# A change to a kernel

A Trainium2 kernel in raw Bass. Each change is traced through the code before it is run; then its result is given, and at the end why.

## The inputs

The reference program's inputs, by name, type and shape:

~~~text
L0_attn_hidden_states: float32 [2, 512, 512]
L0_attn_in_proj_w: float32 [18560, 512]
L0_attn_conv_w: float32 [10240, 1, 4]
L0_attn_conv_b: float32 [10240]
L0_attn_dt_bias: float32 [128]
L0_attn_A_log: float32 [128]
L0_attn_D: float32 [128]
L0_attn_norm_weight: float32 [8192]
L0_attn_out_proj_w: float32 [512, 8192]
L0_ffn_W: float32 [512, 512]
L0_ffn_b: float32 [512]
L0_ffn_A: float32 [64, 512]
L0_ffn_B: float32 [512, 64]
L0_ffn_gate_w: float32 [4, 512]
L0_ffn_gate_b: float32 [4]
~~~

## The kernel

This version passes the check below. Parts that the changes do not touch are left out, as marked.

~~~python
from contextlib import ExitStack
import numpy as np
import concourse.bass as bass
from concourse import mybir
F32 = mybir.dt.float32
F32R = mybir.dt.float32r
ALU = mybir.AluOpType
ACT = mybir.ActivationFunctionType
AXX = mybir.AxisListType.X
P = 128
NB, L, HID = 2, 512, 512
HEADS, HD, STATE, GROUPS, TAPS = 128, 64, 128, 8, 4
INTER = HEADS * HD
GN = GROUPS * STATE
KT = HID // P
NJ = L // P
NS = NJ - 1
STEPS = INTER // P
PER_GROUP = STEPS // GROUPS
EPS = 1e-5
RANKS = (8, 16, 32, 64)
MAXR = RANKS[-1]
NR = len(RANKS)
AG = MAXR + NR
UNITS = 2 * GROUPS + STEPS
# ... lines 26 to 34 stand in the diff
PRO_DVE_ABS = PRO_DVE_XT + 2
PRO_DVE_AG = PRO_DVE_ABS + 2
PRO_DVE_SC = PRO_DVE_AG + 4
PRO_DVE_CS = PRO_DVE_SC + 15
PRO_DVE_DTT = PRO_DVE_CS + 1
PRO_DVE_UM = PRO_DVE_DTT + 16
# ... lines 41 to 47 stand in the diff
        def sb(name, shape, dt=F32):
            return ctx.enter_context(nc.sbuf_tensor(name, shape, dt))
        def sem(name):
            return ctx.enter_context(nc.semaphore(name))
        cs_dram = nc.dram_tensor("cs_rows", [NB, HEADS, L], F32, kind="Internal").ap()
        ec_dram = nc.dram_tensor("ec_rows", [NB, HEADS, L], F32, kind="Internal").ap()
        ident = sb("ident", [P, P])
        causal = sb("causal", [P, P])
        ones = sb("ones", [P, 1])
        chunked = sb("chunked", [P, L])
        par_sb = sb("par_sb", [P, UNITS, NPAR])
        hp = sb("hp", [P, 2])
        nA = sb("nA", [P, 2])
        w_b_sb = sb("w_b_sb", [MAXR, HID])
# ... lines 62 to 69 stand in the diff
        cs_tok = sb("cs_tok", [P, NB, NJ, HEADS])
        dt_tok = sb("dt_tok", [P, NB, NJ, HEADS])
        dd_tok = sb("dd_tok", [P, NB, NS, HEADS])
        cd_bc = sb("cd_bc", [P, NB, NS - 1, HEADS])
        acc = sb("acc", [P, NB, NJ, HID])
        raw = sb("raw", [P, 2, 2 * KT * P])
        wh = sb("wh", [P, 2, 2 * KT * P], F32R)
        wl = sb("wl", [P, 2, 2 * KT * P], F32R)
# ... lines 78 to 83 left out
        cv = sb("cv", [P, 2, L])
        h2 = sb("h2", [P, 2, L])
        xt = sb("xt", [P, NJ, P])
        xd = sb("xd", [P, NS, P])
        S = sb("S", [P, NS, P])
        yo = sb("yo", [P, NS * P])
        tg = sb("tg", [P, L])
        sg = sb("sg", [P, 2, L])
# ... lines 92 to 98 stand in the diff
        gflat = gt[:, :, :].rearrange("p g c -> p (g c)")
        xn = gflat[:, 0:NJ * HID].rearrange("p (j d) -> p j d", j=NJ)
# ... lines 101 to 108 stand in the diff
        rstd = sb("rstd", [P, NJ])
        ag = sb("ag", [P, NJ, AG])
        sc = sb("sc", [P, NJ, NR])
        smax = sb("smax", [P, NJ])
        eq = sb("eq", [P, NJ, NR])
        ex = sb("ex", [P, NJ, NR])
        se = sb("se", [P, NJ])
        rse = sb("rse", [P, NJ])
        pr = sb("pr", [P, NJ, NR])
        psel = sb("psel", [P, NJ])
        rpsel = sb("rpsel", [P, NJ])
        msk = sb("msk", [P, NR, NJ])
# ... lines 121 to 133 stand in the diff
        ld_cs = [sem(f"ld_cs{i}") for i in range(2)]
        ld_ec = [sem(f"ld_ec{i}") for i in range(2)]
        st_cs, st_out = sem("st_cs"), sem("st_out")
        pv, pa, pp, pe_ = sem("pro_dve"), sem("pro_act"), sem("pro_pool"), sem("pro_pe")
        a_tap, a_th, a_tg, a_rl, a_ex, a_s1, a_xh, a_sq, a_wh, a_wn, a_woh, a_bt = (sem(n) for n in (
            "a_tap", "a_th", "a_tg", "a_rl", "a_ex", "a_s1", "a_xh", "a_sq", "a_wh", "a_wn", "a_woh", "a_bt"))
        p_wl, p_wol, p_xl, p_sqa, p_rr = (sem(n) for n in ("p_wl", "p_wol", "p_xl", "p_sqa", "p_rr"))
        v_tap, v_h2, v_x, v_xd, v_m, v_s, v_y1, v_off, v_add, v_xg, v_sg, v_g, v_ms, v_acc = (sem(n) for n in (
            "v_tap", "v_h2", "v_x", "v_xd", "v_m", "v_s", "v_y1", "v_off", "v_add", "v_xg", "v_sg", "v_g", "v_ms",
            "v_acc"))
        t_b, t_c, t_gm, t_bt, t_hs, t_g, t_t, t_st, t_d, t_off, t_out, t_ss = (sem(n) for n in (
            "t_b", "t_c", "t_gm", "t_bt", "t_hs", "t_g", "t_t", "t_st", "t_d", "t_off", "t_out", "t_ss"))
        def did(n, per=1, k=None):
            return n * per + (CR + (per if k is None else k))
        def landed(n):
            return 16 * (n // 2 + 1)
        def squares(b, m):
            return CR + (b * STEPS + m + 1) - (b * STEPS + m) // PER_GROUP - 1
        def start(eng, sems):
            for s in sems:
                eng.sem_inc(s, CR)
        def has(m):
            return 0 <= m < STEPS
        def chunk(c):
            return slice(P * c, P * (c + 1))
# ... lines 159 to 166 stand in the diff
            sp.dma_start(b_row[:, :], b_ffn.unsqueeze(0).broadcast_to([P, HID])).then_inc(ld_const, 16)
            sp.dma_start(bg_row[:, :], b_gate.unsqueeze(0).broadcast_to([P, NR])).then_inc(ld_const, 16)
            def load_pair(n, src):
# ... lines 170 to 182 stand in the diff
                sp.dma_start(ec_dram[b], ecT).then_inc(st_cs, 16)
                sp.wait_ge(st_cs, b * 32 + 32)
                for m in range(-2, STEPS):
                    n = b * STEPS + m
                    if has(m + 2):
                        load_pair(b * LOADS + GROUPS + m + 2, w_step[m + 2])
                    if has(m):
                        sp.wait_ge(p_wol, did(n - 2))
                        sp.dma_start(raw_o[:, m % 2, :], w_out[m]).then_inc(ld_rawo[m % 2], 16)
                    if has(m + 1):
                        sp.wait_ge(a_ex, did(n - 1))
                        sp.dma_start(cs_row[:, (m + 1) % 2, :, :].rearrange("p h l -> p (h l)"),
                                     cs_dram[b:b + 1, 2 * m + 2:2 * m + 4, :].rearrange("a h l -> a (h l)")
                                     .broadcast_to([P, 2 * L])).then_inc(ld_cs[(m + 1) % 2], 16)
                    if has(m):
                        sp.wait_ge(v_off, did(n - 2))
                        for h in range(2):
                            sp.dma_start(ec_row[HD * h:HD * (h + 1), m % 2, :],
                                         ec_dram[b, 2 * m + h:2 * m + h + 1, P:L].broadcast_to([HD, NS * P])) \
                                .then_inc(ld_ec[m % 2], 16)
                sp.wait_ge(v_acc, did(b * GROUPS + (GROUPS - 1), NJ))
                sp.dma_start(out[b].rearrange("(j p) d -> p j d", p=P), acc[:, b, :, :]).then_inc(st_out, 16)
            sp.wait_ge(st_out, NB * 16)
        @block.scalar
# ... lines 207 to 213 stand in the diff
            def last_tap(un, u, src):
                act.wait_ge(v_h2, did(un - 2))
                act.activation(cv[:, u, :], src[:, :], ACT.Identity, bias=par_sb[:, un % UNITS, TAPS:TAPS + 1],
                               scale=par_sb[:, un % UNITS, TAPS - 1:TAPS]).then_inc(a_tap, 1)
            def tanh_conv(un, u, dst):
                act.wait_ge(v_tap, did(un, 3))
                act.activation(dst[:, :], cv[:, u, :], ACT.Tanh, scale=0.5).then_inc(a_th, 1)
            def rises(b, m, h):
                for j in range(NJ):
                    e = act.activation(mt[:, m % 2, h, chunk(j)], cs_row[:, m % 2, h, chunk(j)], ACT.Relu,
# ... lines 224 to 239 stand in the diff
                act.activation(ex[:, :, :], sc[:, :, :], ACT.Exp).then_inc(pa, 1)
                act.wait_ge(pv, b * PRO_DVE + PRO_DVE_CS)
                act.activation(ecT, csT, ACT.Exp).then_inc(pa, 1)
                for c in range(NS):
# ... lines 244 to 278 stand in the diff
                        act.wait_ge(v_xg, did(n - 2))
                        act.wait_ge(t_out, did(n - 4))
                        act.activation(xh[:, u, :], xg[:, u, :], ACT.Copy).then_inc(a_xh, 1)
                        if (m - 2) % PER_GROUP == 0:
# ... lines 283 to 290 stand in the diff
                        rises(b, m, 0)
                        act.wait_ge(t_hs, did(n))
                        last_tap(un, u, bh)
                    if has(m - 1):
                        act.wait_ge(t_st, did(n - 1))
                        act.wait_ge(t_off, did(n - 2))
                        act.activation(S[:, 0, :], bt[:, 0:P], ACT.Copy).then_inc(a_s1, 1)
                    if has(m):
# ... lines 299 to 301 left out
                        act.activation(mt[:, u], mt[:, u], ACT.Exp, scale=-1.0).then_inc(a_ex, 1)
                    if has(m - 1):
                        act.wait_ge(ld_rawo[1 - u], landed(n - 1))
                        act.activation(raw_o[:, 1 - u, :], raw_o[:, 1 - u, :], ACT.Identity,
                                       scale=par_sb[:, 2 * GROUPS + m - 1, 6:7]).then_inc(a_wn, 1)
                    if has(m):
                        act.wait_ge(t_g, did(n))
                        act.wait_ge(v_sg, did(n - 1))
                        act.activation(tg[:, :], bg[:, :], ACT.Tanh, scale=0.5).then_inc(a_tg, 1)
                    if has(m - 1):
                        act.wait_ge(a_wn, did(n - 1))
                        act.wait_ge(t_out, did(n - 3))
                        act.activation(woh[:, 1 - u, :], raw_o[:, 1 - u, :], ACT.Copy).then_inc(a_woh, 1)
                    if has(m + 2):
                        if m >= 0:
                            act.wait_ge(t_g, did(n))
                        else:
                            act.wait_ge(t_c, did(b * GROUPS + GROUPS + m))
                        split_hi(b * LOADS + GROUPS + m + 2)
        @block.gpsimd
        def _(pool):
            start(pool, (p_wl, p_wol, p_xl, p_sqa, p_rr))
            pool.memset(ident[:, :], 0.0).then_inc(const_ok, 1)
            pool.memset(causal[:, :], 0.25).then_inc(const_ok, 1)
# ... lines 326 to 342 stand in the diff
                pool.wait_ge(a_wh, did(n))
                for part in pieces(2 * KT * P):
                    e = pool.tensor_tensor(wl[:, n % 2, part], raw[:, n % 2, part], wh[:, n % 2, part].bitcast(F32),
                                           ALU.subtract)
                e.then_inc(p_wl, 1)
            def rms(g):
                pool.wait_ge(v_ms, did(g))
                pool.tensor_tensor(rr[:, :], ms[:, :], minus_half[:, :], ALU.pow).then_inc(p_rr, 1)
# ... lines 351 to 368 stand in the diff
                        rms((n - 2) // PER_GROUP - 1)
                    if has(m - 2):
                        pool.wait_ge(a_xh, did(n - 2))
                        for part in pieces(L):
                            e = pool.tensor_tensor(xl[:, u, part], xg[:, u, part], xh[:, u, part].bitcast(F32),
                                                   ALU.subtract)
                        e.then_inc(p_xl, 1)
                        if (m - 2) % PER_GROUP:
# ... lines 377 to 383 stand in the diff
                        for part in pieces(HID):
                            e = pool.tensor_tensor(wol[:, 1 - u, part], raw_o[:, 1 - u, part],
                                                   woh[:, 1 - u, part].bitcast(F32), ALU.subtract)
                        e.then_inc(p_wol, 1)
                    if has(m + 2):
                        split_lo(b * LOADS + GROUPS + m + 2)
                rms(b * GROUPS + (GROUPS - 1))
        @block.tensor
        def _(pe):
            start(pe, (t_b, t_c, t_gm, t_bt, t_hs, t_g, t_t, t_st, t_d, t_off, t_out, t_ss))
            pe.wait_ge(const_ok, CONST)
            def three(dst, lhs, rhs, stop=True):
                pairs = [(lhs[a], rhs[c]) for a, c in ((0, 0), (0, 1), (1, 0))]
                for n, (a, c) in enumerate(pairs):
                    for k in range(KT):
                        mm = pe.matmul(dst, a(k), c(k), start=(n == 0 and k == 0),
                                       stop=(stop and n == 2 and k == KT - 1))
# ... lines 401 to 410 stand in the diff
                for j in range(NJ):
                    for k in range(KT):
                        mm = pe.transpose(bo[j][:, chunk(k)], xn[:, j, chunk(k)], ident[:, :])
                mm.then_inc(pe_, 1)
                pe.wait_ge(pv, b * PRO_DVE + PRO_DVE_XT)
# ... lines 416 to 444 stand in the diff
                        for j in range(NJ):
# ... lines 446 to 486 stand in the diff
                        pe.wait_ge(v_x, did(n - 1))
                        if m == 1:
                            pe.wait_ge(a_bt, did(b * GROUPS + (GROUPS - 1)))
                        for c in range(NS):
                            mm = pe.matmul(bt[:, chunk(c)], btok[:, g, c, :], xd[:, c, :], start=True, stop=True)
                        mm.then_inc(t_st, 1)
# ... lines 493 to 496 left out
                        for j in range(NJ):
                            for h in range(2):
                                mm = pe.matmul(by[HD * h:HD * (h + 1), chunk(j)], xt[:, j, HD * h:HD * (h + 1)],
                                               mt[:, 1 - u, h, chunk(j)], start=True, stop=True)
                        mm.then_inc(t_d, 1)
# ... lines 502 to 509 stand in the diff
                            mm = pe.matmul(bt[:, chunk(c)], S[:, c, :], ct[:, g, chunk(c + 1)], start=True, stop=True)
                        mm.then_inc(t_off, 1)
                    if has(m - 2):
                        first = (m - 2) % PER_GROUP == 0
                        pe.wait_ge(p_xl, did(n - 2))
                        pe.wait_ge(p_wol, did(n - 2))
                        if m == 2:
                            pe.wait_ge(a_bt, did(b * GROUPS + (GROUPS - 1)))
                            pe.wait_ge(v_g, did(b * GROUPS + (GROUPS - 1)))
                        for j in range(NJ):
                            if first and m > 2:
                                pe.wait_ge(v_acc, did((n - 2) // PER_GROUP - 1, NJ, j + 1))
                            for k, (a, c) in enumerate(((xh, woh), (xh, wol), (xl, woh))):
                                mm = pe.matmul(bo[j][:, :], a[:, u, chunk(j)], c[:, u, :], start=(first and k == 0),
                                               stop=False, skip_group_check=True)
                        mm.then_inc(t_out, 1)
                    if has(m):
                        pe.wait_ge(v_h2, did(un))
                        pe.wait_ge(v_off, did(n - 1))
                        for j in range(NJ):
                            mm = pe.transpose(bt[:, chunk(j)], h2[:, u, chunk(j)], ident[:, :])
                        mm.then_inc(t_t, 1)
                    if has(m - 2) and (m - 2) % PER_GROUP == PER_GROUP - 1:
                        pe.wait_ge(p_sqa, squares(b, m - 2))
                        pe.wait_ge(v_xg, did(min(n - 1, b * STEPS + STEPS - 1)))
                        for j in range(NJ):
                            mm = pe.matmul(by[:, j:j + 1], sqa[:, chunk(j)], ones[:, 0:1], start=True, stop=True)
                        mm.then_inc(t_ss, 1)
# ... lines 538 to 544 stand in the diff
                else:
                    dve.wait_ge(v_tap, did(un, 3, k - 1))
                dve.scalar_tensor_tensor(out=cv[:, u, k:], in0=src[:, 0:L - k],
                                         scalar=par_sb[:, un % UNITS, TAPS - 1 - k:TAPS - k], in1=cv[:, u, k:],
                                         op0=ALU.mult, op1=ALU.add).then_inc(v_tap, 1)
            def silu_conv(un, u, src, dst):
                dve.wait_ge(a_th, did(un))
                dve.scalar_tensor_tensor(out=dst, in0=src[:, :], scalar=1.0, in1=cv[:, u, :],
                                         op0=ALU.add, op1=ALU.mult).then_inc(v_h2, 1)
# ... lines 554 to 557 left out
            def add_group(b, g):
                dve.wait_ge(p_rr, did(g))
                dve.wait_ge(t_out, did(g * PER_GROUP + (PER_GROUP - 1)))
                for j in range(NJ):
                    dve.scalar_tensor_tensor(out=acc[:, b, j, :], in0=bo[j][:, :], scalar=rr[:, j:j + 1],
                                             in1=acc[:, b, j, :], op0=ALU.mult, op1=ALU.add).then_inc(v_acc, 1)
            def next_state(b, i, c):
                for h in range(2):
                    cols = slice(HD * h, HD * (h + 1))
                    dve.scalar_tensor_tensor(out=S[:, c, cols], in0=S[:, c - 1, cols],
                                             scalar=cd_bc[:, b, c - 1, 2 * i + h:2 * i + h + 1],
                                             in1=bt[:, P * c + HD * h:P * c + HD * (h + 1)],
                                             op0=ALU.mult, op1=ALU.add).then_inc(v_s, 1)
            def prologue(b):
                done = [0]
                def tick(ins):
                    done[0] += 1
                    ins.then_inc(pv, 1)
# ... lines 576 to 582 stand in the diff
                for j in range(NJ):
                    tick(dve.bn_aggr(mv[:, j, :], stats[:, j, :]))
                dve.wait_ge(pv, b * PRO_DVE + done[0])
                link(dve.tensor_scalar(ve[:, :], mv[:, :, 1], EPS, None, ALU.add))
                assert done[0] == PRO_DVE_VAR
                dve.wait_ge(pp, b * PRO_POOL + POOL_RSTD)
                dve.wait_ge(v_m, did(b * STEPS - 1))
                for j in range(NJ):
                    link(dve.tensor_scalar(xn[:, j, :], acc[:, b, j, :], mv[:, j, 0:1], rstd[:, j:j + 1],
                                           ALU.subtract, ALU.mult))
# ... lines 593 to 601 stand in the diff
                dve.wait_ge(p_xl, did(b * STEPS - 1))
                dve.wait_ge(t_ss, did(b * GROUPS - 1))
                link(dve.tensor_scalar(dv, bg[:, :], hp[:, 0:1], None, ALU.add))
                link(dve.scalar_tensor_tensor(out=dab, in0=dv, scalar=-1.0, in1=dv, op0=ALU.mult, op1=ALU.max))
                assert done[0] == PRO_DVE_ABS
                link(dve.tensor_scalar(dm, dv, 0.0, None, ALU.max))
                dve.wait_ge(pe_, b * PRO_PE + PE_AG)
                link(dve.tensor_copy(ag[:, :, :].rearrange("p j c -> p (j c)"), bh[:, 0:NJ * AG]))
# ... lines 610 to 617 left out
                dve.wait_ge(pa, b * PRO_ACT + ACT_DE)
# ... lines 619 to 633 left out
                dve.wait_ge(pa, b * PRO_ACT + ACT_EX)
# ... lines 635 to 650 left out
                dve.wait_ge(pa, b * PRO_ACT + ACT_DEC)
                dve.wait_ge(t_off, did(b * STEPS - 1))
                link(dve.scalar_tensor_tensor(out=dtd, in0=dec, scalar=0.25, in1=dtT[:, 0:NS * P], op0=ALU.mult,
                                              op1=ALU.mult))
                assert done[0] == PRO_DVE_DTD
                dve.wait_ge(pe_, b * PRO_PE + PE_UT)
                link(dve.tensor_copy(uT, by[0:MAXR, :]))
                assert done[0] == PRO_DVE_UT
            for b in range(NB):
                prologue(b)
                for g in range(GROUPS + 1):
# ... lines 662 to 682 stand in the diff
                    n, un, u = b * STEPS + m, b * UNITS + 2 * GROUPS + m, m % 2
                    ended = (n - 2) // PER_GROUP - 1 if m - 2 >= PER_GROUP and (m - 2) % PER_GROUP == 0 else None
                    if ended is not None:
                        mean_square(ended)
                    heads = slice(2 * m - 2, 2 * m)
                    if has(m - 1):
                        dve.wait_ge(t_t, did(n - 1))
                        dve.wait_ge(t_st, did(n - 2))
                        if m == 1:
                            dve.wait_ge(pa, b * PRO_ACT + ACT_TABD)
                        dve.tensor_tensor(xd[:, :, :].rearrange("p j (h c) -> p j h c", h=2),
                                          bt[:, 0:NS * P].rearrange("p (j h c) -> p j h c", j=NS, h=2),
                                          dd_tok[:, b, :, heads].unsqueeze(3).broadcast_to([P, NS, 2, HD]),
                                          ALU.mult).then_inc(v_xd, 1)
                        dve.wait_ge(t_d, did(n - 2))
                        dve.tensor_tensor(xt[:, :, :].rearrange("p j (h c) -> p j h c", h=2),
                                          bt[:, :].rearrange("p (j h c) -> p j h c", j=NJ, h=2),
                                          dt_tok[:, b, :, heads].unsqueeze(3).broadcast_to([P, NJ, 2, HD]),
                                          ALU.mult).then_inc(v_x, 1)
# ... lines 702 to 709 left out
                    if has(m - 1):
                        dve.wait_ge(v_s, did(n - 1, 4, 2))
                        next_state(b, m - 1, 2)
                        dve.wait_ge(t_d, did(n - 1))
                        dve.scalar_tensor_tensor(out=by[:, :], in0=h2[:, 1 - u, :],
                                                 scalar=par_sb[:, 2 * GROUPS + m - 1, 5:6], in1=by[:, :],
                                                 op0=ALU.mult, op1=ALU.add).then_inc(v_y1, 1)
                    if ended is not None:
                        add_group(b, ended)
                    if has(m):
# ... lines 720 to 722 left out
                        dve.scalar_tensor_tensor(out=sg[:, u, :], in0=tg[:, :], scalar=1.0, in1=bg[:, :],
                                                 op0=ALU.add, op1=ALU.mult).then_inc(v_sg, 1)
                    if has(m - 1):
                        dve.wait_ge(t_off, did(n - 1))
                        dve.wait_ge(ld_ec[1 - u], 2 * landed(n - 1))
                        dve.tensor_tensor(yo[:, :], bt[:, 0:NS * P], ec_row[:, 1 - u, :], ALU.mult).then_inc(v_off, 1)
                        dve.wait_ge(v_off, did(n - 1))
                        dve.wait_ge(v_y1, did(n - 1))
                        dve.tensor_tensor(by[:, P:], by[:, P:], yo[:, :], ALU.add).then_inc(v_add, 1)
                        dve.wait_ge(v_add, did(n - 1))
                        dve.wait_ge(p_xl, did(n - 3))
                        dve.wait_ge(a_sq, did(n - 3))
                        dve.tensor_tensor(xg[:, 1 - u, :], by[:, :], sg[:, 1 - u, :], ALU.mult).then_inc(v_xg, 1)
                    if has(m):
                        dve.wait_ge(a_ex, did(n))
                        dve.wait_ge(v_g, did(b * GROUPS + min(m, GROUPS - 1)))
                        dve.tensor_tensor(mt[:, u], mt[:, u],
                                          gt[:, m % GROUPS, :].unsqueeze(1).broadcast_to([P, 2, L]),
                                          ALU.mult).then_inc(v_m, 1)
# ... lines 742 to 745 left out
def kernel(**inputs):
# ... lines 747 to 765 left out
    given = dict(
# ... lines 767 to 771 left out
        w_ffn=at["ffn_W"].T.reshape(KT, P, HID).transpose(1, 0, 2).reshape(P, -1),
# ... lines 773 to 785 left out
~~~

## The check

Each version is built for the chip and then run in the instruction-level simulator with its race detector on. The run must end, and the outputs must be finite and agree with the reference within bounds. A version can fail by a data race, a semaphore race, a deadlock, NaN or inf, wrong values, a read of memory that it has not written, or a refusal by the build. The simulator fills memory that was never written with NaN and refuses most reads of bytes that still belong to an earlier tile.

## Change 1, to the kernel above

~~~diff
--- before.py
+++ after.py
@@ -26,9 +26,9 @@
 LOADS = GROUPS + STEPS
 NPAR = 7
 SERIES = [1.0 / (2 * k + 1) for k in range(8)]
-(ACT_XT, ACT_DT, ACT_AG, ACT_FFN, ACT_DE, ACT_EX, ACT_E, ACT_DEC, ACT_TAB, ACT_TABD), PRO_ACT = range(1, 11), 10
+(ACT_DT, ACT_AG, ACT_FFN, ACT_XT, ACT_DE, ACT_EX, ACT_E, ACT_DEC, ACT_TAB, ACT_TABD), PRO_ACT = range(1, 11), 10
 (POOL_RSTD, POOL_DT, POOL_AG, POOL_FFN, POOL_ACC), PRO_POOL = range(1, 6), 5
-(PE_XT, PE_DT, PE_AG, PE_FFN, PE_UT, PE_CS, PE_TABD, PE_LORA), PRO_PE = range(1, 9), 8
+(PE_XT, PE_DT, PE_AG, PE_FFN, PE_UT, PE_LORA, PE_CS, PE_TABD), PRO_PE = range(1, 9), 8
 PRO_DVE_VAR = 2 * NJ + 1
 PRO_DVE_XN = PRO_DVE_VAR + NJ
 PRO_DVE_XT = PRO_DVE_XN + NJ
@@ -41,7 +41,7 @@
 PRO_DVE_DTD = PRO_DVE_UM + 1
 PRO_DVE_UT = PRO_DVE_DTD + 1
 PRO_DVE = PRO_DVE_UT + NJ
-CONST = 9
+CONST, SCALED = 6, 3
 CR = 4
 def mixer_kernel(nc, x, w_step, w_bc, w_dt, w_out, par, headpar, w_ffn, w_ag, w_b, b_ffn, b_gate, out):
     with ExitStack() as ctx:
@@ -62,8 +62,8 @@
         b_row = sb("b_row", [P, HID])
         bg_row = sb("bg_row", [P, NR])
         minus_half = sb("minus_half", [P, NJ])
-        xTh = sb("xTh", [P, KT, L], F32R)
-        xTl = sb("xTl", [P, KT, L], F32R)
+        xTh = sb("xTh", [P, NB, KT, L], F32R)
+        xTl = sb("xTl", [P, NB, KT, L], F32R)
         gt = sb("gt", [P, GROUPS, L])
         ct = sb("ct", [P, GROUPS, L])
         btok = sb("btok", [P, GROUPS, NS, P])
@@ -92,7 +92,7 @@
         xg = sb("xg", [P, 2, L])
         xh = sb("xh", [P, 2, L], F32R)
         xl = sb("xl", [P, 2, L], F32R)
-        sq = sb("sq", [P, 2, L])
+        sq = sb("sq", [P, L])
         sqa = sb("sqa", [P, L])
         ms = sb("ms", [P, NJ])
         rr = sb("rr", [P, NJ])
@@ -101,8 +101,8 @@
         um = gflat[:, 6 * L:6 * L + NJ * MAXR].rearrange("p (j c) -> p j c", j=NJ)
         uT = gflat[0:MAXR, 7 * L:8 * L]
         raw_f = mt[:, :, :, :].rearrange("p a b c -> p (a b c)")
-        whf = wh[:, :, :].rearrange("p a c -> p (a c)")
-        wlf = wl[:, :, :].rearrange("p a c -> p (a c)")
+        whf = [xTh[:, 1 - b].rearrange("p k t -> p (k t)") for b in range(NB)]
+        wlf = [xTl[:, 1 - b].rearrange("p k t -> p (k t)") for b in range(NB)]
         stats = sb("stats", [P, NJ, 6])
         mv = sb("mv", [P, NJ, 2])
         ve = sb("ve", [P, NJ])
@@ -121,13 +121,14 @@
         seen = sb("seen", [P, NR, NJ])
         dv, dm, dab, de = (cs_row[:, a, c, :] for a in range(2) for c in range(2))
         dz, dw, dh, dden = sg[:, 0], sg[:, 1], tg[:, :], xg[:, 0]
-        dtT, csT, ecT = xg[:, 1], sq[:, 0], sq[:, 1]
+        dtT, csT, ecT = xg[:, 1], sq[:, :], tg[:, :]
         dec, dtd = yo[:, :], S[:, :, :].rearrange("p c k -> p (c k)")
         def bank(name):
             return ctx.enter_context(nc.psum_tensor(name, [P, L], F32))
         bo = [bank(f"bo{j}") for j in range(NJ)]
         bh, bg, bt, by = bank("bh"), bank("bg"), bank("bt"), bank("by")
-        ld_const, const_ok = sem("ld_const"), sem("const_ok")
+        bank_b, bank_c = (bh, bt), (bg, by)
+        ld_const, const_ok, scaled = sem("ld_const"), sem("const_ok"), sem("scaled")
         ld_x, ld_pw = sem("ld_x"), sem("ld_pw")
         ld_raw = [sem(f"ld_raw{i}") for i in range(2)]
         ld_rawo = [sem(f"ld_rawo{i}") for i in range(2)]
@@ -159,8 +160,9 @@
         block = ctx.enter_context(nc.Block())
         @block.sync
         def _(sp):
-            sp.dma_start(acc[:, :, :, :].rearrange("p b j d -> p (b j) d"),
-                         x.rearrange("b (j p) d -> p (b j) d", p=P)).then_inc(ld_x, 16)
+            def load_x(b):
+                sp.dma_start(acc[:, b], x[b].rearrange("(j p) d -> p j d", p=P)).then_inc(ld_x, 16)
+            load_x(0)
             sp.dma_start(par_sb[:, :, :], par).then_inc(ld_const, 16)
             sp.dma_start(hp[:, :], headpar).then_inc(ld_const, 16)
             sp.dma_start(w_b_sb[:, :], w_b).then_inc(ld_const, 16)
@@ -170,13 +172,15 @@
                 sp.wait_ge(p_wl, did(n - 2))
                 sp.dma_start(raw[:, n % 2, :], src).then_inc(ld_raw[n % 2], 16)
             for b in range(NB):
-                sp.wait_ge(t_d, did(b * STEPS - 1))
-                sp.dma_start(raw_f, w_ffn).then_inc(ld_pw, 16)
                 sp.wait_ge(p_wol, did(b * STEPS - 1))
                 sp.dma_start(raw_o[:, 0, :], w_dt).then_inc(ld_pw, 16)
                 sp.dma_start(raw_o[:, 1, 0:KT * AG], w_ag).then_inc(ld_pw, 16)
+                sp.wait_ge(t_d, did(b * STEPS - 1))
+                sp.dma_start(raw_f, w_ffn).then_inc(ld_pw, 16)
                 for g in range(GROUPS):
                     load_pair(b * LOADS + g, w_bc[g])
+                    if b == 0 and g == 1:
+                        load_x(1)
                 sp.wait_ge(pv, b * PRO_DVE + PRO_DVE_CS)
                 sp.dma_start(cs_dram[b], csT).then_inc(st_cs, 16)
                 sp.wait_ge(pa, b * PRO_ACT + ACT_E)
@@ -207,7 +211,7 @@
         def _(act):
             start(act, (a_tap, a_th, a_tg, a_rl, a_ex, a_s1, a_xh, a_sq, a_wh, a_wn, a_woh, a_bt))
             act.wait_ge(ld_const, 80)
-            act.activation(nA[:, 0:1], hp[:, 1:2], ACT.Exp).then_inc(const_ok, 1)
+            act.activation(nA[:, 0:1], hp[:, 1:2], ACT.Exp).then_inc(scaled, 1)
             def split_hi(n):
                 act.wait_ge(ld_raw[n % 2], landed(n))
                 act.activation(wh[:, n % 2, :], raw[:, n % 2, :], ACT.Copy).then_inc(a_wh, 1)
@@ -224,16 +228,17 @@
                                        bias=cs_tok[:, b, j, 2 * m + h:2 * m + h + 1], scale=-1.0)
                 e.then_inc(a_rl, 1)
             for b in range(NB):
-                act.wait_ge(pe_, b * PRO_PE + PE_XT)
-                for j in range(NJ):
-                    e = act.activation(xTh[:, :, chunk(j)], bo[j][:, :].rearrange("p (k t) -> p k t", k=KT), ACT.Copy)
-                e.then_inc(pa, 1)
                 act.wait_ge(ld_pw, b * 48 + 48)
-                act.wait_ge(t_g, did(b * STEPS - 1))
                 act.wait_ge(t_out, did(b * STEPS - 1))
                 act.activation(woh[:, 0, :], raw_o[:, 0, :], ACT.Copy).then_inc(pa, 1)
                 act.activation(woh[:, 1, 0:KT * AG], raw_o[:, 1, 0:KT * AG], ACT.Copy).then_inc(pa, 1)
-                act.activation(whf, raw_f, ACT.Copy).then_inc(pa, 1)
+                act.activation(whf[b], raw_f, ACT.Copy).then_inc(pa, 1)
+                for g in range(2):
+                    split_hi(b * LOADS + g)
+                act.wait_ge(pe_, b * PRO_PE + PE_XT)
+                for j in range(NJ):
+                    e = act.activation(xTh[:, b, :, chunk(j)], bo[j][:, :].rearrange("p (k t) -> p k t", k=KT), ACT.Copy)
+                e.then_inc(pa, 1)
                 act.wait_ge(pv, b * PRO_DVE + PRO_DVE_ABS)
                 act.activation(de, dab, ACT.Exp, scale=-1.0).then_inc(pa, 1)
                 act.wait_ge(pv, b * PRO_DVE + PRO_DVE_SC)
@@ -244,35 +249,32 @@
                     e = act.activation(dec[:, chunk(c)], csT[:, chunk(c)], ACT.Exp, scale=-1.0,
                                        bias=csT[:, P * c + P - 1:P * c + P])
                 e.then_inc(pa, 1)
-                for g in range(-1, GROUPS + 1):
-                    if g + 1 < GROUPS:
-                        if g >= 1:
-                            act.wait_ge(t_c, did(b * GROUPS + g - 1))
-                        else:
-                            act.wait_ge(pe_, b * PRO_PE + PE_FFN)
+                for g in range(GROUPS + 1):
+                    if g < GROUPS:
+                        act.wait_ge(t_b, did(b * GROUPS + g))
+                        last_tap(b * UNITS + 2 * g, 0, bank_b[g % 2])
+                        act.wait_ge(t_c, did(b * GROUPS + g))
+                        last_tap(b * UNITS + 2 * g + 1, 1, bank_c[g % 2])
+                    if 1 <= g < GROUPS - 1:
+                        act.wait_ge(t_c, did(b * GROUPS + g - 1))
                         split_hi(b * LOADS + g + 1)
-                    if 0 <= g < GROUPS:
-                        act.wait_ge(t_b, did(b * GROUPS + g))
-                        last_tap(b * UNITS + 2 * g, 0, bh)
-                        act.wait_ge(t_c, did(b * GROUPS + g))
-                        last_tap(b * UNITS + 2 * g + 1, 1, bg)
-                    if g == 1:
-                        act.wait_ge(pe_, b * PRO_PE + PE_CS)
-                        act.activation(cs_tok[:, b], bt[:, :].rearrange("p (j h) -> p j h", j=NJ), ACT.Copy)
-                        act.activation(dt_tok[:, b], by[:, :].rearrange("p (j h) -> p j h", j=NJ), ACT.Copy) \
-                            .then_inc(pa, 1)
-                    if g == 2:
-                        act.wait_ge(pe_, b * PRO_PE + PE_TABD)
-                        act.activation(dd_tok[:, b], bt[:, 0:NS * P].rearrange("p (j h) -> p j h", j=NS), ACT.Copy)
-                        act.activation(cd_bc[:, b], by[:, 0:(NS - 1) * P].rearrange("p (j h) -> p j h", j=NS - 1),
-                                       ACT.Copy).then_inc(pa, 1)
+                    if g < GROUPS:
+                        tanh_conv(b * UNITS + 2 * g, 0, bank_b[g % 2])
+                        tanh_conv(b * UNITS + 2 * g + 1, 1, bank_c[g % 2])
                     if g >= 1:
                         act.wait_ge(t_bt, did(b * GROUPS + g - 1))
-                        act.activation(btok[:, g - 1], bo[2 * (g % 2) + 1][:, 0:NS * P]
-                                       .rearrange("p (c k) -> p c k", c=NS), ACT.Copy).then_inc(a_bt, 1)
-                    if 0 <= g < GROUPS:
-                        tanh_conv(b * UNITS + 2 * g, 0, bh)
-                        tanh_conv(b * UNITS + 2 * g + 1, 1, bg)
+                        act.activation(btok[:, g - 1], bo[3][:, 0:NS * P].rearrange("p (c k) -> p c k", c=NS),
+                                       ACT.Copy).then_inc(a_bt, 1)
+                    if g == 4:
+                        act.wait_ge(pe_, b * PRO_PE + PE_CS)
+                        act.activation(cs_tok[:, b], bo[0][:, :].rearrange("p (j h) -> p j h", j=NJ), ACT.Copy)
+                        act.activation(dt_tok[:, b], bo[1][:, :].rearrange("p (j h) -> p j h", j=NJ), ACT.Copy) \
+                            .then_inc(pa, 1)
+                    if g == 5:
+                        act.wait_ge(pe_, b * PRO_PE + PE_TABD)
+                        act.activation(dd_tok[:, b], bo[0][:, 0:NS * P].rearrange("p (j h) -> p j h", j=NS), ACT.Copy)
+                        act.activation(cd_bc[:, b], bo[1][:, 0:(NS - 1) * P].rearrange("p (j h) -> p j h", j=NS - 1),
+                                       ACT.Copy).then_inc(pa, 1)
                 for m in range(-2, STEPS + 2):
                     n, un, u = b * STEPS + m, b * UNITS + 2 * GROUPS + m, m % 2
                     if has(m - 2):
@@ -283,8 +285,8 @@
                             act.wait_ge(t_ss, did((n - 2) // PER_GROUP - 1))
                             act.activation(sqa[:, :], xg[:, u, :], ACT.Square).then_inc(a_sq, 1)
                         else:
-                            act.wait_ge(p_sqa, squares(b, m - 4))
-                            act.activation(sq[:, u, :], xg[:, u, :], ACT.Square).then_inc(a_sq, 1)
+                            act.wait_ge(p_sqa, squares(b, m - 3))
+                            act.activation(sq[:, :], xg[:, u, :], ACT.Square).then_inc(a_sq, 1)
                     if has(m):
                         act.wait_ge(ld_cs[u], landed(n))
                         act.wait_ge(t_d, did(n - 2))
@@ -326,17 +328,17 @@
             pool.memset(ones[:, :], 1.0).then_inc(const_ok, 1)
             pool.memset(minus_half[:, :], -0.5).then_inc(const_ok, 1)
             pool.memset(chunked[:, :], 1.0).then_inc(const_ok, 1)
-            pool.wait_ge(const_ok, 6)
+            pool.wait_ge(const_ok, 5)
             pool.affine_select(out=ident[:, :], in_=ident[:, :], compare_op=ALU.not_equal, fill=1.0, base=0,
                                pattern=[[-1, P]], channel_multiplier=1)
             pool.affine_select(out=causal[:, :], in_=causal[:, :], compare_op=ALU.is_ge, fill=0.0, base=0,
                                pattern=[[1, P]], channel_multiplier=-1)
             pool.memset(chunked[:, :].rearrange("p (j c) -> p j c", j=NJ)[:, :, 0:1], 0.0).then_inc(const_ok, 1)
-            pool.tensor_scalar(nA[:, 1:2], nA[:, 0:1], -1.0, 1.0, ALU.mult, ALU.mult).then_inc(const_ok, 1)
-            pool.wait_ge(ld_const, 80)
-            pool.tensor_scalar(par_sb[:, :, 5:6], par_sb[:, :, 5:6], 0.5, 1.0, ALU.mult, ALU.mult) \
-                .then_inc(const_ok, 1)
-            pool.wait_ge(const_ok, CONST)
+            def scale_consts():
+                pool.wait_ge(scaled, 1)
+                pool.tensor_scalar(nA[:, 1:2], nA[:, 0:1], -1.0, 1.0, ALU.mult, ALU.mult).then_inc(scaled, 1)
+                pool.tensor_scalar(par_sb[:, :, 5:6], par_sb[:, :, 5:6], 0.5, 1.0, ALU.mult, ALU.mult) \
+                    .then_inc(scaled, 1)
             def pieces(width):
                 return [slice(c, c + 256) for c in range(0, width, 256)]
             def split_lo(n):
@@ -351,18 +353,22 @@
             for b in range(NB):
                 pool.wait_ge(pv, b * PRO_DVE + PRO_DVE_VAR)
                 pool.tensor_tensor(rstd[:, :], ve[:, :], minus_half[:, :], ALU.pow).then_inc(pp, 1)
+                if b == 0:
+                    pool.wait_ge(ld_const, 80)
+                    scale_consts()
                 pool.wait_ge(pa, b * PRO_ACT + ACT_FFN)
                 pool.tensor_tensor(wol[:, 0, :], raw_o[:, 0, :], woh[:, 0, :].bitcast(F32), ALU.subtract) \
                     .then_inc(pp, 1)
                 pool.tensor_tensor(wol[:, 1, 0:KT * AG], raw_o[:, 1, 0:KT * AG],
                                    woh[:, 1, 0:KT * AG].bitcast(F32), ALU.subtract).then_inc(pp, 1)
-                pool.tensor_tensor(wlf, raw_f, whf.bitcast(F32), ALU.subtract).then_inc(pp, 1)
-                pool.wait_ge(pv, b * PRO_DVE + PRO_DVE_XN)
-                for j in range(NJ):
-                    e = pool.tensor_tensor(acc[:, b, j, :], acc[:, b, j, :], b_row[:, :], ALU.add)
-                e.then_inc(pp, 1)
+                pool.tensor_tensor(wlf[b], raw_f, whf[b].bitcast(F32), ALU.subtract).then_inc(pp, 1)
                 for g in range(GROUPS):
                     split_lo(b * LOADS + g)
+                    if g == 1:
+                        pool.wait_ge(pv, b * PRO_DVE + PRO_DVE_XN)
+                        for j in range(NJ):
+                            e = pool.tensor_tensor(acc[:, b, j, :], acc[:, b, j, :], b_row[:, :], ALU.add)
+                        e.then_inc(pp, 1)
                 for m in range(-2, STEPS + 2):
                     n, u = b * STEPS + m, m % 2
                     if m - 2 >= PER_GROUP and (m - 2) % PER_GROUP == 0:
@@ -377,7 +383,7 @@
                             pool.wait_ge(a_sq, did(n - 2))
                             pool.wait_ge(p_sqa, squares(b, m - 3))
                             for part in pieces(L):
-                                e = pool.tensor_tensor(sqa[:, part], sqa[:, part], sq[:, u, part], ALU.add)
+                                e = pool.tensor_tensor(sqa[:, part], sqa[:, part], sq[:, part], ALU.add)
                             e.then_inc(p_sqa, 1)
                     if has(m - 1):
                         pool.wait_ge(a_woh, did(n - 1))
@@ -401,10 +407,10 @@
                 return mm
             def weights(w, u, kind):
                 return lambda k: w[:, u, (kind * KT + k) * P:(kind * KT + k + 1) * P]
-            def tokens(t, j=None):
-                return lambda k: t[:, k, :] if j is None else t[:, k, chunk(j)]
-            def project(dst, u, kind):
-                return three(dst[:, :], (weights(wh, u, kind), weights(wl, u, kind)), (tokens(xTh), tokens(xTl)))
+            def tokens(t, b, j=None):
+                return lambda k: t[:, b, k, :] if j is None else t[:, b, k, chunk(j)]
+            def project(dst, b, u, kind):
+                return three(dst[:, :], (weights(wh, u, kind), weights(wl, u, kind)), (tokens(xTh, b), tokens(xTl, b)))
             for b in range(NB):
                 pe.wait_ge(v_acc, did(b * GROUPS - 1, NJ))
                 pe.wait_ge(pv, b * PRO_DVE + PRO_DVE_XN)
@@ -416,29 +422,33 @@
                 pe.wait_ge(pp, b * PRO_POOL + POOL_DT)
                 pe.wait_ge(v_sg, did(b * STEPS - 1))
                 three(bg[:, :], tuple((lambda k, w=w: w[:, 0, chunk(k)]) for w in (woh, wol)),
-                      (tokens(xTh), tokens(xTl))).then_inc(pe_, 1)
+                      (tokens(xTh, b), tokens(xTl, b))).then_inc(pe_, 1)
                 pe.wait_ge(pp, b * PRO_POOL + POOL_AG)
                 pe.wait_ge(v_h2, did(b * UNITS - 1))
                 for j in range(NJ):
-                    mm = three(bh[:, AG * j:AG * (j + 1)], (tokens(xTh, j), tokens(xTl, j)),
+                    mm = three(bh[:, AG * j:AG * (j + 1)], (tokens(xTh, b, j), tokens(xTl, b, j)),
                                tuple((lambda k, w=w: w[:, 1, AG * k:AG * (k + 1)]) for w in (woh, wol)))
                 mm.then_inc(pe_, 1)
                 pe.wait_ge(pp, b * PRO_POOL + POOL_FFN)
                 for j in range(NJ):
-                    mm = three(bo[j][:, :], (tokens(xTh, j), tokens(xTl, j)),
-                               tuple((lambda k, w=w: w[:, HID * k:HID * (k + 1)]) for w in (whf, wlf)), stop=False)
+                    mm = three(bo[j][:, :], (tokens(xTh, b, j), tokens(xTl, b, j)),
+                               tuple((lambda k, w=w: w[:, HID * k:HID * (k + 1)]) for w in (whf[b], wlf[b])), stop=False)
                 mm.then_inc(pe_, 1)
                 for g in range(GROUPS + 1):
                     if g < GROUPS:
                         pe.wait_ge(p_wl, did(b * LOADS + g))
-                        if g >= 1:
-                            pe.wait_ge(v_h2, did(b * UNITS + 2 * g - 2))
+                        if g == 0:
+                            pe.wait_ge(pv, b * PRO_DVE + PRO_DVE_AG)
+                        elif g == 1:
+                            pe.wait_ge(v_off, did(b * STEPS - 1))
                         else:
-                            pe.wait_ge(pv, b * PRO_DVE + PRO_DVE_AG)
-                        project(bh, g % 2, 0).then_inc(t_b, 1)
-                        if g >= 1:
-                            pe.wait_ge(v_h2, did(b * UNITS + 2 * g - 1))
-                        project(bg, g % 2, 1).then_inc(t_c, 1)
+                            pe.wait_ge(v_h2, did(b * UNITS + 2 * g - 4))
+                        project(bank_b[g % 2], b, g % 2, 0).then_inc(t_b, 1)
+                        if g == 1:
+                            pe.wait_ge(pv, b * PRO_DVE + PRO_DVE_UT)
+                        elif g >= 2:
+                            pe.wait_ge(v_h2, did(b * UNITS + 2 * g - 3))
+                        project(bank_c[g % 2], b, g % 2, 1).then_inc(t_c, 1)
                     if g == 0:
                         pe.wait_ge(pv, b * PRO_DVE + PRO_DVE_UM)
                         pe.wait_ge(v_ms, did(b * GROUPS - 1))
@@ -446,41 +456,43 @@
                             mm = pe.transpose(by[0:MAXR, chunk(j)], um[:, j, :], ident[:, :])
                         mm.then_inc(pe_, 1)
                     if g == 1:
-                        pe.wait_ge(pv, b * PRO_DVE + PRO_DVE_UT)
-                        pe.wait_ge(v_off, did(b * STEPS - 1))
-                        for dst, src in ((bt, csT), (by, dtT)):
+                        for j in range(NJ):
+                            mm = pe.matmul(bo[j][:, :], uT[:, chunk(j)], w_b_sb[:, :], start=False, stop=True)
+                        mm.then_inc(pe_, 1)
+                    if g == 4:
+                        for dst, src in ((bo[0], csT), (bo[1], dtT)):
                             for j in range(NJ):
                                 mm = pe.transpose(dst[:, chunk(j)], src[:, chunk(j)], ident[:, :])
                         mm.then_inc(pe_, 1)
+                    if g == 5:
                         pe.wait_ge(pa, b * PRO_ACT + ACT_TAB)
                         for c in range(NS):
-                            pe.transpose(bt[:, chunk(c)], dtd[:, chunk(c)], ident[:, :])
+                            pe.transpose(bo[0][:, chunk(c)], dtd[:, chunk(c)], ident[:, :])
                         for c in range(1, NS):
-                            mm = pe.matmul(by[:, chunk(c - 1)], ecT[:, P * c + P - 1:P * c + P].broadcast_to([P, P]),
+                            mm = pe.matmul(bo[1][:, chunk(c - 1)],
+                                           ecT[:, P * c + P - 1:P * c + P].broadcast_to([P, P]),
                                            ident[:, :], start=True, stop=True)
                         mm.then_inc(pe_, 1)
-                        for j in range(NJ):
-                            mm = pe.matmul(bo[j][:, :], uT[:, chunk(j)], w_b_sb[:, :], start=False, stop=True)
-                        mm.then_inc(pe_, 1)
-                        pe.wait_ge(pv, b * PRO_DVE + PRO_DVE)
                     if g >= 1:
                         n, u = b * GROUPS + g - 1, (g - 1) % 2
+                        if g == 1:
+                            pe.wait_ge(pv, b * PRO_DVE + PRO_DVE)
                         pe.wait_ge(v_h2, did(b * UNITS + 2 * g - 1))
-                        pe.wait_ge(v_g, did(n - 2))
-                        pe.wait_ge(a_bt, did(n - 2))
-                        for j in range(NJ):
-                            mm = pe.matmul(bo[2 * (g % 2)][:, chunk(j)], h2[:, u, chunk(j)], ct[:, g - 1, chunk(j)],
+                        pe.wait_ge(v_g, did(n - 1))
+                        for j in range(NJ):
+                            mm = pe.matmul(bo[2][:, chunk(j)], h2[:, u, chunk(j)], ct[:, g - 1, chunk(j)],
                                            start=True, stop=True)
                         mm.then_inc(t_gm, 1)
+                        pe.wait_ge(a_bt, did(n - 1))
                         for c in range(NS):
-                            mm = pe.transpose(bo[2 * (g % 2) + 1][:, chunk(c)], h2[:, u, chunk(c)], ident[:, :])
+                            mm = pe.transpose(bo[3][:, chunk(c)], h2[:, u, chunk(c)], ident[:, :])
                         mm.then_inc(t_bt, 1)
                 for m in range(STEPS + 2):
                     n, un, u = b * STEPS + m, b * UNITS + 2 * GROUPS + m, m % 2
                     if has(m):
                         pe.wait_ge(p_wl, did(b * LOADS + GROUPS + m))
-                        pe.wait_ge(v_h2, did(un - 1 if m else un - 2))
-                        project(bh, u, 0).then_inc(t_hs, 1)
+                        pe.wait_ge(v_h2, did(un - 1 if m else un - 4))
+                        project(bh, b, u, 0).then_inc(t_hs, 1)
                     if has(m - 1):
                         g = (m - 1) % GROUPS
                         pe.wait_ge(v_xd, did(n - 1))
@@ -502,8 +514,8 @@
                     if has(m):
                         pe.wait_ge(v_sg, did(n - 1))
                         if m == 0:
-                            pe.wait_ge(v_h2, did(un - 1))
-                        project(bg, u, 1).then_inc(t_g, 1)
+                            pe.wait_ge(v_h2, did(un - 3))
+                        project(bg, b, u, 1).then_inc(t_g, 1)
                     if has(m - 1):
                         pe.wait_ge(v_s, did(n - 1, 4))
                         for c in range(NS):
@@ -538,7 +550,6 @@
         @block.vector
         def _(dve):
             start(dve, (v_tap, v_h2, v_x, v_xd, v_m, v_s, v_y1, v_off, v_add, v_xg, v_sg, v_g, v_ms, v_acc))
-            dve.wait_ge(const_ok, CONST)
             def tap(un, u, src, k):
                 if k == 1:
                     dve.wait_ge(a_tap, did(un))
@@ -576,7 +587,7 @@
                 def link(ins):
                     tick(ins)
                     dve.wait_ge(pv, b * PRO_DVE + done[0])
-                dve.wait_ge(ld_x, 16)
+                dve.wait_ge(ld_x, 16 * b + 16)
                 for j in range(NJ):
                     tick(dve.bn_stats(stats[:, j, :], acc[:, b, j, :]))
                 dve.wait_ge(pv, b * PRO_DVE + done[0])
@@ -593,9 +604,11 @@
                 assert done[0] == PRO_DVE_XN
                 dve.wait_ge(pa, b * PRO_ACT + ACT_XT)
                 for j in range(NJ):
-                    link(dve.tensor_tensor(xTl[:, :, chunk(j)], bo[j][:, :].rearrange("p (k t) -> p k t", k=KT),
-                                           xTh[:, :, chunk(j)].bitcast(F32), ALU.subtract))
+                    link(dve.tensor_tensor(xTl[:, b, :, chunk(j)], bo[j][:, :].rearrange("p (k t) -> p k t", k=KT),
+                                           xTh[:, b, :, chunk(j)].bitcast(F32), ALU.subtract))
                 assert done[0] == PRO_DVE_XT
+                dve.wait_ge(const_ok, CONST)
+                dve.wait_ge(scaled, SCALED)
                 dve.wait_ge(pe_, b * PRO_PE + PE_DT)
                 dve.wait_ge(a_ex, did(b * STEPS - 1))
                 dve.wait_ge(a_sq, did(b * STEPS - 1))
@@ -662,21 +675,21 @@
                     un = b * UNITS + 2 * g
                     if g < GROUPS:
                         for k in range(1, TAPS):
-                            tap(un, 0, bh, k)
+                            tap(un, 0, bank_b[g % 2], k)
                         for k in range(1, TAPS):
-                            tap(un + 1, 1, bg, k)
+                            tap(un + 1, 1, bank_c[g % 2], k)
                     if g == 1:
                         dve.wait_ge(pe_, b * PRO_PE + PE_LORA)
                         dve.wait_ge(pp, b * PRO_POOL + POOL_ACC)
                         for j in range(NJ):
                             dve.tensor_tensor(acc[:, b, j, :], bo[j][:, :], acc[:, b, j, :], ALU.add).then_inc(pv, 1)
                     if g < GROUPS:
-                        silu_conv(un, 0, bh, h2[:, g % 2, :])
-                        silu_conv(un + 1, 1, bg, ct[:, g, :])
+                        silu_conv(un, 0, bank_b[g % 2], h2[:, g % 2, :])
+                        silu_conv(un + 1, 1, bank_c[g % 2], ct[:, g, :])
                     if g >= 1:
                         dve.wait_ge(t_gm, did(b * GROUPS + g - 1))
                         dve.tensor_tensor(gt[:, g - 1, :].rearrange("p (j c) -> p j c", j=NJ),
-                                          bo[2 * (g % 2)][:, :].rearrange("p (j c) -> p j c", j=NJ),
+                                          bo[2][:, :].rearrange("p (j c) -> p j c", j=NJ),
                                           causal[:, :].unsqueeze(1).broadcast_to([P, NJ, P]), ALU.mult) \
                             .then_inc(v_g, 1)
                 for m in range(STEPS + 2):
~~~

### Trace

1. Hunks in order.
- Renumbered `ACT_*` and `PE_*` ticks.
- `CONST, SCALED = 6, 3`.
- `xTh`, `xTl` gain an NB axis; `sq` loses one.
- `whf`, `wlf` become lists over `xTh[:, 1 - b]`, `xTl[:, 1 - b]`.
- `csT` takes all of `sq`, `ecT` takes `tg`.
- `bank_b = (bh, bt)`, `bank_c = (bg, by)`; new semaphore `scaled`.
- sync: the x load is split by batch, both halves on `ld_x`; `raw_f` loads later; `load_x(1)` sits after `load_pair` at `g == 1`.
- scalar: weight splits and two `split_hi` come before XT; tables move to g=4 and 5 on `bo[0]`, `bo[1]`; `sq` has one slot.
- gpsimd: `scale_consts`; the bias add moves after `split_lo(1)`.
- tensor: alternating banks, LORA at g=1, tables at g=4/5, Gram in `bo[2]`, transposes in `bo[3]`.
- vector: const waits move; it waits `ld_x` at `16 * b + 16`.

2. Counters. The gpsimd memsets give `const_ok` 5, and the chunked memset makes 6 = CONST. On `scaled`, ScalarE gives 1, gpsimd waits 1 and then adds 2, so 3 = SCALED. The wait for 1 can be met only by ScalarE, because gpsimd's own increments follow it. Program order on PE is XT, DT, AG, FFN, UT, LORA, CS, TABD. On ScalarE it is DT, AG, FFN, XT, DE, EX, E, DEC, TAB, TABD. Both match their tuples.

3. Space. The growth is 16384 bytes for `xTh`/`xTl` less 2048 for `sq`, so it needs a sum.
- Constants through `minus_half`: 9460.
- `xTh`, `xTl`: 32768. `gt`, `ct`: 32768. `btok`: 12288.
- Four tables: 13312. `acc`: 16384. `raw`, `wh`, `wl`: 24576.
- Left-out lines 78 to 83, taken from use (`raw_o`, `woh`, `wol`, `cs_row`, `ec_row`, `mt`): 12288 + 8192 + 3072 + 8192 = 31744.
- `cv` through `rr`: 4096·2 + 2048 + 1536·3 + 2048 + 4096 + 12288 + 4096 + 32 = 37408.
- Small tiles: 1712.

The total is 212420. The Trainium skill's SBUF page leaves about 208 KiB. By this sum it fits with a few hundred bytes over; the unseen declarations keep that provisional.

4. FFN weights in the other batch's slot. For b=1, `act.activation(whf[b], raw_f, ACT.Copy)` overwrites `xTh[:, 0]`, which PE read all through batch 0. Is that ordered? ScalarE first passes `act.wait_ge(t_out, did(b * STEPS - 1))`, and the last `t_out` follows every `project` on PE. The Trainium skill says matmuls complete in program order. For b=0, `xTh[:, 1]` is written as FFN weights before PE reads them. The width is 4·512 = 2048, as `raw_f` has. The dropped `t_g` wait is implied by `t_out`, which also covers the early `split_hi` into `wh`.

5. The single `sq`. The Square of m-2 waits `squares(b, m - 3)`, so gpsimd has added the previous square. At batch end, may `csT` overwrite `sq` under gpsimd's last add? VectorE waits `t_ss, did(b * GROUPS - 1)`, and PE's sums wait `p_sqa`. That orders it. `ecT` in `tg` is read by PE (TABD, awaited by ScalarE at g=5) and by the store. SP waits `st_cs` before issuing `ld_cs`, which ScalarE awaits before the first `tg` write of the steps.

6. Banks. At g=0, `bh` waits AG; at g=1, `bt` waits the last `v_off` and `by` waits `PRO_DVE_UT`. At g=2, `v_h2` did(2g-4) is unit 0, the last user of `bh`. At g=7 the banks are `bt`, `by`, last used by units 10 and 11: 2g-4 = 10, 2g-3 = 11. At m=0, `bh` waits un-4 = unit 12 and `bg` waits unit 13, which are g=6's pair. `bo[0]`, `bo[1]` at g=4 come after PE passed `pv` PRO_DVE at g=1, so the LORA sums are out. At g=5 they wait ACT_TAB. `bo[2]` waits `v_g` n-1 and `bo[3]` waits `a_bt` n-1. Every overwrite has its reader's wait.

7. Could the new order hang? SP issues all three `ld_pw` loads before the pairs, and pairs 0 and 1 need only start counts. gpsimd does rstd first, so XN, XT on PE, then XT on ScalarE proceed. VectorE's wait for POOL_ACC at g=1 needs `split_lo(1)`, which needs `split_hi(1)` from the prologue. ScalarE's `split_hi(2)` needs pair 2, which needs `p_wl` did(0). No cycle appears in the printed lines.

8. The split x load. Both halves run `sp.dma_start(acc[:, b], ...).then_inc(ld_x, 16)`, and VectorE in batch 0 does `dve.wait_ge(ld_x, 16 * b + 16)`, which is 16. Must `load_x(0)` have completed before `load_x(1)` issues? SP's waits between them at b=0 are as follows.
- `p_wol` at did(-1) = -1 + 5 = 4.
- `t_d` at did(-1) = 4.
- In `load_pair(0)`, `p_wl` at did(-2) = 3.
- In `load_pair(1)`, `p_wl` at did(-1) = 4.

All four are met by `start`, which adds CR = 4 at the head of the gpsimd and PE programs, before any data. None depends on `ld_x`. `load_x(1)` then issues at g=1. The first gate tied to `ld_x` is in `load_pair(2)`, `p_wl` did(0) = 5, which gpsimd gives after rstd, which follows VectorE's variance; that stands one trip too late.

9. Consequence. Two DMAs are in flight on one semaphore. The Trainium skill's DMA page says up to 16 engines each post a +1 as their shares finish, and that with two DMAs sharing one semaphore a wait can pass before the first has landed. It adds that issue on one queue does not order completion. So `ld_x` may reach 16 with, say, 15 from `load_x(0)` and 1 from `load_x(1)`. VectorE would then run `bn_stats` on `acc[:, 0]` early. Nothing orders the increment of `load_x(1)` after the wait for 16. At b=1 the wait is 32, the full total, and is sound.

10. Compare the other shared DMA semaphores. `ld_const` is awaited only at 80, all five loads; `ld_pw` at 48, all three. `ld_raw` has one semaphore per slot, with reissue gated by `p_wl`. Only `ld_x` is awaited at a partial total with another DMA free to increment it.

11. Weighing. Banks, overlays, tick order and constants close; space closes narrowly. The `ld_x` wait at 16 can be met by increments of either load on every schedule, since the missing edge is structural, and it is the first wait of VectorE's prologue. A stale read of `acc` would be its consequence, but the semaphore fault stands before it. The forecast is a semaphore race on `ld_x`.

Verdict before the run: it fails with a semaphore race (chance of passing: 8 in 100).

### Result

The version failed with a semaphore race.

~~~text
SemaphoreRace: DVE (I-17748) waits for semaphore $103 ld_x >= 16, which can be met by SP (I-52) (incremented it to 16) and also by SP (I-67) (incremented it to 32): on hardware the wait may pass after either.
~~~

## Trying a fix

Steps 8 and 9 found it: SP's I-52 is `load_x(0)`, I-67 is `load_x(1)`, and DVE's I-17748 waits `ld_x` ($103) at 16. A repair must count each load separately; one semaphore per batch does so without stalling SP's later loads. Step 10's other semaphores stand.

~~~diff
--- before.py
+++ after.py
@@ -130,5 +130,5 @@
         bank_b, bank_c = (bh, bt), (bg, by)
         ld_const, const_ok, scaled = sem("ld_const"), sem("const_ok"), sem("scaled")
-        ld_x, ld_pw = sem("ld_x"), sem("ld_pw")
+        ld_x, ld_pw = [sem(f"ld_x{b}") for b in range(NB)], sem("ld_pw")
         ld_raw = [sem(f"ld_raw{i}") for i in range(2)]
         ld_rawo = [sem(f"ld_rawo{i}") for i in range(2)]
@@ -162,5 +162,5 @@
         def _(sp):
             def load_x(b):
-                sp.dma_start(acc[:, b], x[b].rearrange("(j p) d -> p j d", p=P)).then_inc(ld_x, 16)
+                sp.dma_start(acc[:, b], x[b].rearrange("(j p) d -> p j d", p=P)).then_inc(ld_x[b], 16)
             load_x(0)
             sp.dma_start(par_sb[:, :, :], par).then_inc(ld_const, 16)
@@ -588,5 +588,5 @@
                     tick(ins)
                     dve.wait_ge(pv, b * PRO_DVE + done[0])
-                dve.wait_ge(ld_x, 16 * b + 16)
+                dve.wait_ge(ld_x[b], 16)
                 for j in range(NJ):
                     tick(dve.bn_stats(stats[:, j, :], acc[:, b, j, :]))
~~~

Each `ld_x[b]` receives one DMA's 16 increments, and VectorE waits for all 16, so the other batch's load cannot satisfy the wait. The patch adds one semaphore and no SBUF bytes or new wait. The first fault stopped the run in VectorE's prologue, so a later fault in the banks, overlays or moved constant waits could still show; the traced orderings of these close in the printed lines. Chance of passing: 85 in 100.

The patched version passed the check.

The run confirms that one semaphore per load cures the fault. It is not the only repair, so "must count each load separately" was too strict: an increment that a wait does not count is also safe when it is ordered after that wait or after the increments that the wait counted, so SP could have held `load_x(1)` until `ld_x` had reached 16. The wait on `ld_x[b]` counts one DMA alone, and no order between the two loads is added. The split load and its overlap stay; one semaphore more is spent. No other printed place needs the same mending. The banks, overlays and moved waits passed together, none tested alone, and the patched version was not run on a chip.

## Why change 1 failed

Step 9 gives the rule: a partial total on a semaphore shared by DMAs in flight does not identify which load has landed. Before the change a single DMA carried both batches, so 16 was the full total.

A chip could give wrong values (not run): the DMA page that step 9 cites reports stale partitions in this pattern, and here `bn_stats` could read parts of `acc[:, 0]` before they landed.

The trace in hindsight. The forecast before the change was run was right. Steps 8 and 9 decided it, and step 10 singled out `ld_x` among the DMA semaphores.

Step 3 rested on left-out declarations (`raw_o`, `woh`, `wol`, `cs_row`, `ec_row`, `mt`), sized from use. The build got through to the simulator, so its space doubt is closed, though not its few hundred bytes exactly. The patched version, which differs only in `ld_x`, also closes for the simulator the bank, overlay and deadlock doubts of steps 4 to 7.

To carry over. Where several DMAs share a semaphore, as when one load is split, check every wait below the final total: each DMA that the wait does not count must be ordered after that wait, or after the increments that the wait counts, or else have a semaphore of its own.
